# Linear-attention layer stack with an output gate from a routed expert FFN

A Trainium2 kernel in Tile, and a series of changes to it. Each change is traced through the code, then its result is given.

The kernel first normalizes eight batch entries in `enter`, keeping `x_tok`, `res`, `hT` and `zT` as one tile per entry for the whole run, and `route` then picks one expert per entry and gathers its weights by indirect DMA. `attention` and `ffn` are generators: `step` appends a new one to `under_way` and advances every member by one stage, oldest first, so the stages of neighbouring entries interleave. Matmuls and transposes go to PSUM tiles of tag `bank` (four slots of one bank) or `banks2` (two slots of two banks), and the scalar and vector engines move the results to SBUF tiles. Weights of a layer are loaded by `load_layer` into two-slot tags, while `expert_ffn` overwrites `zT[b]` with the gate that `leave` multiplies in before the output DMA. Semaphores and slot waits are derived from the order in which the code reads and writes the tiles.

## The inputs

The reference program's inputs, by name, type and shape:

~~~text
L0_attn_x: float32 [8, 512, 128]
L0_attn_Wq: float32 [8, 128, 128]
L0_attn_bq: float32 [8, 128]
L0_attn_Wk: float32 [8, 128, 128]
L0_attn_bk: float32 [8, 128]
L0_attn_Wv: float32 [8, 128, 128]
L0_attn_bv: float32 [8, 128]
L0_attn_Wo: float32 [8, 128, 128]
L0_attn_bo: float32 [8, 128]
L0_attn_g1: float32 [8, 128]
L0_attn_be1: float32 [8, 128]
L0_attn_g2: float32 [8, 128]
L0_attn_be2: float32 [8, 128]
L0_attn_W1: float32 [8, 128, 512]
L0_attn_c1: float32 [8, 512]
L0_attn_W2: float32 [8, 512, 128]
L0_attn_c2: float32 [8, 128]
L0_attn_gf: float32 [128]
L0_attn_bef: float32 [128]
L0_ffn_ln_g: float32 [128]
L0_ffn_ln_b: float32 [128]
L0_ffn_bn_g: float32 [128]
L0_ffn_bn_b: float32 [128]
L0_ffn_bn_mean: float32 [128]
L0_ffn_bn_var: float32 [128]
L0_ffn_Wr: float32 [128, 8]
L0_ffn_br: float32 [8]
L0_ffn_W_down: float32 [8, 128, 64]
L0_ffn_b_down: float32 [8, 64]
L0_ffn_W_up: float32 [8, 64, 128]
L0_ffn_b_up: float32 [8, 128]
~~~

## The kernel

This version passes the check below.

~~~python
from contextlib import ExitStack
import concourse.bass as bass
import concourse.tile as tile
from concourse import mybir
from concourse._compat import with_exitstack
from concourse.masks import make_identity
F32 = mybir.dt.float32
I32 = mybir.dt.int32
AF = mybir.ActivationFunctionType
ALU = mybir.AluOpType
AX = mybir.AxisListType
PSUM = bass.MemoryType.PSUM
P = 128
LN_EPS = 1e-05
DEN_EPS = 1e-06
@with_exitstack
def linear_attention_stack_gated_by_routed_ffn(
    ctx: ExitStack,
    tc: tile.TileContext,
    x: bass.AP,
    Wq: bass.AP,
    bq: bass.AP,
    Wk: bass.AP,
    bk: bass.AP,
    Wv: bass.AP,
    bv: bass.AP,
    Wo: bass.AP,
    bo: bass.AP,
    g1: bass.AP,
    be1: bass.AP,
    g2: bass.AP,
    be2: bass.AP,
    W1: bass.AP,
    c1: bass.AP,
    W2: bass.AP,
    c2: bass.AP,
    gf: bass.AP,
    bef: bass.AP,
    ln_g: bass.AP,
    ln_b: bass.AP,
    bn_g: bass.AP,
    bn_b: bass.AP,
    bn_mean: bass.AP,
    bn_var: bass.AP,
    Wr: bass.AP,
    br: bass.AP,
    W_down: bass.AP,
    b_down: bass.AP,
    W_up: bass.AP,
    b_up: bass.AP,
    out: bass.AP,
):
    nc = tc.nc
    B, S, D = x.shape
    L = Wq.shape[0]
    F = W1.shape[2]
    E, _, HE = W_down.shape
    H = 16
    DH = D // H
    T = S // P
    FC = F // P
    KVW = D + H
    const = ctx.enter_context(tc.tile_pool(name="const", bufs=1))
    state = ctx.enter_context(tc.tile_pool(name="state", bufs=1))
    wpool = ctx.enter_context(tc.tile_pool(name="weights", bufs=2))
    work = ctx.enter_context(tc.tile_pool(name="work", bufs=3))
    small = ctx.enter_context(tc.tile_pool(name="small", bufs=8))
    ps1 = ctx.enter_context(tc.tile_pool(name="ps1", bufs=4, space=PSUM))
    ps2 = ctx.enter_context(tc.tile_pool(name="ps2", bufs=2, space=PSUM))
    def bank(name):
        return ps1.tile([P, 512], F32, tag="bank", name=name)
    def two_banks(name):
        return ps2.tile([P, T, 256], F32, tag="banks2", name=name)
    x_tok = []
    for b in range(B):
        t = state.tile([P, T, D], F32, tag=f"x{b}", name=f"x{b}")
        nc.sync.dma_start(t, x[b].rearrange("(p t) d -> p t d", t=T))
        x_tok.append(t)
    per_layer = [("bq", bq), ("g1", g1), ("be1", be1), ("g2", g2), ("be2", be2)]
    singles = [
        ("ln_g", ln_g),
        ("ln_b", ln_b),
        ("bn_g", bn_g),
        ("bn_b", bn_b),
        ("bn_mean", bn_mean),
        ("bn_var", bn_var),
    ]
    n_rows = L * len(per_layer) + L * FC + len(singles)
    rows = const.tile([n_rows, P], F32, tag="rows", name="rows")
    at = {}
    r = 0
    for name, v in per_layer:
        nc.scalar.dma_start(rows[r : r + L, :], v)
        at[name] = r
        r += L
    nc.scalar.dma_start(
        rows[r : r + L * FC, :], c1.rearrange("l (c p) -> (l c) p", p=P)
    )
    at["c1"] = r
    r += L * FC
    for name, v in singles:
        nc.scalar.dma_start(rows[r : r + 1, :], v.unsqueeze(0))
        at[name] = r
        r += 1
    def load_layer(l):
        w = {}
        for name, shape in (
            ("q", [P, D]),
            ("kv", [P, 2, D]),
            ("o", [P, D]),
            ("w1", [P, F]),
            ("w2", [P, FC, D]),
            ("vec", [P, 8, D]),
        ):
            w[name] = wpool.tile(shape, F32, tag=f"w_{name}", name=f"w_{name}{l}")
        nc.sync.dma_start(w["q"], Wq[l])
        nc.sync.dma_start(w["kv"][:, 0, :], Wk[l])
        nc.sync.dma_start(w["kv"][:, 1, :], Wv[l])
        vecs = [bk[l], bv[l], g1[l], be1[l], c2[l], g2[l], be2[l]]
        if l + 1 < L:
            vecs.append(bo[l + 1])
        for i, v in enumerate(vecs):
            nc.sync.dma_start(w["vec"][:, i, :], v.partition_broadcast(P))
        nc.sync.dma_start(w["o"], Wo[l])
        nc.sync.dma_start(w["w1"], W1[l])
        nc.sync.dma_start(w["w2"], W2[l].rearrange("(c p) d -> p c d", p=P))
        vec = w["vec"]
        w["bk"], w["bv"] = vec[:, 0, :], vec[:, 1, :]
        w["scale1"], w["shift1"] = vec[:, 2, :], vec[:, 3, :]
        nc.gpsimd.tensor_add(w["shift1"], vec[:, 3, :], vec[:, 4, :])
        w["scale2"], w["shift2"] = vec[:, 5, :], vec[:, 6, :]
        if l + 1 < L:
            nc.gpsimd.tensor_add(w["shift2"], vec[:, 6, :], vec[:, 7, :])
        return w
    layer = load_layer(0)
    ends = const.tile([P, 3, D], F32, tag="ends", name="ends")
    for i, v in enumerate((bo[0], gf, bef)):
        nc.scalar.dma_start(ends[:, i, :], v.partition_broadcast(P))
    wr_sb = const.tile([P, E], F32, tag="wr", name="wr")
    nc.scalar.dma_start(wr_sb, Wr)
    br_sb = const.tile([B, E], F32, tag="br", name="br")
    nc.scalar.dma_start(br_sb, br.partition_broadcast(B))
    ident = const.tile([P, P], F32, tag="ident", name="ident")
    make_identity(nc, ident)
    neg_half = const.tile([P, T], F32, tag="neg_half", name="neg_half")
    nc.gpsimd.memset(neg_half, -0.5)
    ones8 = const.tile([B, P], F32, tag="ones8", name="ones8")
    nc.gpsimd.memset(ones8, 1.0)
    mask = const.tile([P, KVW], F32, tag="mask", name="mask")
    nc.gpsimd.memset(mask, 1.0)
    for view, inner in (
        (mask[:, 0:D].rearrange("p (h m) -> p h m", m=DH), [[0, DH]]),
        (mask[:, D:KVW], []),
    ):
        nc.gpsimd.affine_select(
            out=view,
            in_=view,
            compare_op=ALU.is_ge,
            fill=0.0,
            base=0,
            pattern=[[-DH, H]] + inner,
            channel_multiplier=1,
        )
        nc.gpsimd.affine_select(
            out=view,
            in_=view,
            compare_op=ALU.is_ge,
            fill=0.0,
            base=DH - 1,
            pattern=[[DH, H]] + inner,
            channel_multiplier=-1,
        )
    pick = const.tile([HE, B, P], F32, tag="pick", name="pick")
    nc.gpsimd.memset(pick, 1.0)
    nc.gpsimd.affine_select(
        out=pick,
        in_=pick,
        compare_op=ALU.is_equal,
        fill=0.0,
        base=0,
        pattern=[[-1, B], [0, P]],
        channel_multiplier=1,
    )
    iota_e = const.tile([B, E], F32, tag="iota_e", name="iota_e")
    nc.gpsimd.iota(
        iota_e,
        pattern=[[1, E]],
        base=0,
        channel_multiplier=0,
        allow_small_or_imprecise_dtypes=True,
    )
    iota_p = const.tile([P, 1], F32, tag="iota_p", name="iota_p")
    nc.gpsimd.iota(
        iota_p,
        pattern=[[0, 1]],
        base=0,
        channel_multiplier=1,
        allow_small_or_imprecise_dtypes=True,
    )
    NV = 3
    v_ones = []
    for i in range(NV):
        t = const.tile([P, T, KVW], F32, tag=f"v{i}", name=f"v{i}")
        nc.gpsimd.memset(t[:, :, D:KVW], 1.0)
        v_ones.append(t)
    cols_ps = bank("cols_ps")
    nc.tensor.transpose(cols_ps[:, :n_rows], rows, ident[:n_rows, :n_rows])
    cols = const.tile([P, n_rows], F32, tag="cols", name="cols")
    nc.vector.tensor_copy(cols, cols_ps[:, :n_rows])
    def col(name, i=0):
        return cols[:, at[name] + i : at[name] + i + 1]
    def normalize(dst, src):
        stats = small.tile([P, T, 6], F32, tag="stats", name="stats")
        mv = small.tile([P, T, 2], F32, tag="mv", name="mv")
        for t in range(T):
            nc.vector.bn_stats(stats[:, t, :], src[:, t, :])
        for t in range(T):
            nc.vector.bn_aggr(mv[:, t, :], stats[:, t, :])
        rstd = small.tile([P, T], F32, tag="rstd", name="rstd")
        nc.gpsimd.tensor_scalar_add(rstd, mv[:, :, 1], LN_EPS)
        nc.gpsimd.tensor_tensor(rstd, rstd, neg_half, ALU.pow)
        for t in range(T):
            nc.vector.tensor_scalar(
                dst[:, t, :],
                src[:, t, :],
                mv[:, t, 0:1],
                rstd[:, t : t + 1],
                ALU.subtract,
                ALU.mult,
            )
    def to_features(src, name):
        ps = bank(name)
        for t in range(T):
            nc.tensor.transpose(ps[:, bass.ts(t, P)], src[:, t, :], ident)
        return ps
    def over_tokens(v):
        return v.unsqueeze(1).to_broadcast([P, T, D])
    res = [
        state.tile([P, T, D], F32, tag=f"res{b}", name=f"res{b}") for b in range(B)
    ]
    hT = [state.tile([P, S], F32, tag=f"hT{b}", name=f"hT{b}") for b in range(B)]
    zT = [state.tile([P, S], F32, tag=f"zT{b}", name=f"zT{b}") for b in range(B)]
    gate_tok = [z.rearrange("p (t d) -> p t d", t=T) for z in zT]
    zsum = const.tile([P, B], F32, tag="zsum", name="zsum")
    def enter(b):
        xn = work.tile([P, T, D], F32, tag="xn", name=f"xn{b}")
        normalize(xn, x_tok[b])
        ps = to_features(xn, f"xnT_ps{b}")
        nc.scalar.copy(hT[b], ps)
        nc.gpsimd.tensor_tensor(res[b], xn, over_tokens(ends[:, 0, :]), ALU.add)
        zn = work.tile([P, T, D], F32, tag="zn", name=f"zn{b}")
        normalize(zn, xn)
        ps = to_features(zn, f"znT_ps{b}")
        nc.scalar.activation(
            zT[b],
            ps,
            AF.Identity,
            bias=col("ln_b"),
            scale=col("ln_g"),
            accum_out=zsum[:, b : b + 1],
        )
    def route():
        bn_scale = const.tile([P, 1], F32, tag="bn_scale", name="bn_scale")
        nc.gpsimd.tensor_scalar_add(bn_scale, col("bn_var"), LN_EPS)
        nc.gpsimd.tensor_tensor(bn_scale, bn_scale, neg_half[:, 0:1], ALU.pow)
        z_bn = const.tile([P, B], F32, tag="z_bn", name="z_bn")
        nc.vector.tensor_scalar(
            z_bn, zsum, 1.0 / S, col("bn_mean"), ALU.mult, ALU.subtract
        )
        nc.vector.tensor_scalar(z_bn, z_bn, bn_scale, col("bn_g"), ALU.mult, ALU.mult)
        nc.vector.tensor_scalar(z_bn, z_bn, col("bn_b"), None, ALU.add)
        ps = bank("logits_ps")
        nc.tensor.matmul(ps[:B, :E], lhsT=z_bn, rhs=wr_sb, start=True, stop=True)
        prob = const.tile([B, E], F32, tag="prob", name="prob")
        nc.vector.tensor_tensor(prob, ps[:B, :E], br_sb, ALU.add)
        neg_max = const.tile([B, 1], F32, tag="neg_max", name="neg_max")
        nc.vector.tensor_reduce(neg_max, prob, AX.X, ALU.max, negate=True)
        total = const.tile([B, 1], F32, tag="total", name="total")
        nc.scalar.activation(prob, prob, AF.Exp, bias=neg_max, accum_out=total)
        nc.vector.reciprocal(total, total)
        nc.vector.tensor_scalar(prob, prob, total, None, ALU.mult)
        top = const.tile([B, 1], F32, tag="top", name="top")
        nc.vector.tensor_reduce(top, prob, AX.X, ALU.max)
        order = const.tile([B, E], F32, tag="order", name="order")
        nc.vector.tensor_scalar(
            order, prob, top, float(-E), ALU.is_equal, ALU.mult
        )
        nc.vector.tensor_tensor(order, order, iota_e, ALU.add)
        expert = const.tile([B, 1], F32, tag="expert", name="expert")
        nc.vector.tensor_reduce(expert, order, AX.X, ALU.min)
        nc.vector.tensor_scalar(
            expert, expert, float(E), float(E - 1), ALU.add, ALU.min
        )
        expert_i = const.tile([B, 1], I32, tag="expert_i", name="expert_i")
        nc.vector.tensor_copy(expert_i, expert)
        diag = const.tile([B, 2, B], F32, tag="diag", name="diag")
        nc.vector.tensor_scalar(diag[:, 0, :], ident[:B, :B], expert, None, ALU.mult)
        nc.vector.tensor_scalar(diag[:, 1, :], ident[:B, :B], top, None, ALU.mult)
        ps = bank("spread_ps")
        nc.tensor.matmul(
            ps[:, : 2 * B],
            lhsT=ones8,
            rhs=diag.rearrange("k a b -> k (a b)"),
            start=True,
            stop=True,
        )
        spread = const.tile([P, 2, B], F32, tag="spread", name="spread")
        nc.vector.tensor_copy(spread.rearrange("p a b -> p (a b)"), ps[:, : 2 * B])
        index_f = const.tile([P, 2, B], F32, tag="index_f", name="index_f")
        index = const.tile([P, 2, B], I32, tag="index", name="index")
        for i, n in enumerate((D, HE)):
            nc.vector.tensor_scalar(
                index_f[:, i, :], spread[:, 0, :], float(n), iota_p, ALU.mult, ALU.add
            )
        nc.vector.tensor_copy(index, index_f)
        down = const.tile([P, B, HE], F32, tag="down", name="down")
        up = const.tile([HE, B, D], F32, tag="up", name="up")
        down_rows = W_down.rearrange("e d h -> (e d) h")
        up_rows = W_up.rearrange("e h d -> (e h) d")
        for b in range(B):
            nc.gpsimd.indirect_dma_start(
                out=down[:, b, :],
                out_offset=None,
                in_=down_rows,
                in_offset=bass.IndirectOffsetOnAxis(ap=index[:, 0, b : b + 1], axis=0),
            )
            nc.gpsimd.indirect_dma_start(
                out=up[:, b, :],
                out_offset=None,
                in_=up_rows,
                in_offset=bass.IndirectOffsetOnAxis(
                    ap=index[:HE, 1, b : b + 1], axis=0
                ),
            )
        bd = const.tile([B, HE], F32, tag="bd", name="bd")
        nc.gpsimd.indirect_dma_start(
            out=bd,
            out_offset=None,
            in_=b_down,
            in_offset=bass.IndirectOffsetOnAxis(ap=expert_i, axis=0),
        )
        bu = const.tile([HE, D], F32, tag="bu", name="bu")
        nc.vector.memset(bu, 0.0)
        nc.gpsimd.indirect_dma_start(
            out=bu[:B, :],
            out_offset=None,
            in_=b_up,
            in_offset=bass.IndirectOffsetOnAxis(ap=expert_i, axis=0),
        )
        ps = bank("bdT_ps")
        nc.tensor.transpose(ps[:HE, :B], bd, ident[:B, :B])
        bdT = const.tile([HE, B], F32, tag="bdT", name="bdT")
        nc.vector.tensor_copy(bdT, ps[:HE, :B])
        return down, up, bdT, bu, spread[:, 1, :]
    def expert_ffn(b, down, up, bdT, bu, gate):
        ps = bank(f"down_ps{b}")
        nc.tensor.matmul(ps[:HE, :], lhsT=down[:, b, :], rhs=zT[b], start=True, stop=True)
        hid = work.tile([HE, S], F32, tag="hid", name=f"hid{b}")
        nc.scalar.activation(hid, ps[:HE, :], AF.Relu, bias=bdT[:, b : b + 1])
        ps = bank(f"up_ps{b}")
        for t in range(T):
            o = ps[:, bass.ts(t, P)]
            nc.tensor.matmul(
                o, lhsT=hid[:, bass.ts(t, P)], rhs=up[:, b, :], start=True, stop=False
            )
            nc.tensor.matmul(o, lhsT=pick[:, b, :], rhs=bu, start=False, stop=True)
        nc.scalar.activation(
            zT[b],
            ps,
            AF.Silu,
            scale=gate[:, b : b + 1],
        )
    def attention(l, b, w):
        q_ps = bank(f"q_ps{l}_{b}")
        nc.tensor.matmul(q_ps, lhsT=w["q"], rhs=hT[b], start=True, stop=True)
        kv_ps = two_banks(f"kv_ps{l}_{b}")
        for t in range(T):
            nc.tensor.matmul(
                kv_ps[:, t, :],
                lhsT=hT[b][:, bass.ts(t, P)],
                rhs=w["kv"].rearrange("p a d -> p (a d)"),
                start=True,
                stop=True,
            )
        q_phi = work.tile([P, S], F32, tag="q_phi", name=f"q_phi{l}_{b}")
        q_neg = work.tile([P, S], F32, tag="q_neg", name=f"q_neg{l}_{b}")
        nc.scalar.activation(q_phi, q_ps, AF.Identity, bias=col("bq", l))
        nc.vector.tensor_scalar(q_neg, q_phi, 0.0, None, ALU.min)
        nc.scalar.activation(q_neg, q_neg, AF.Exp)
        nc.vector.tensor_scalar(q_phi, q_phi, 0.0, 1.0, ALU.max, ALU.add)
        nc.vector.scalar_tensor_tensor(q_phi, q_neg, -1.0, q_phi, ALU.add, ALU.add)
        k_phi = work.tile([P, T, D], F32, tag="k_phi", name=f"k_phi{l}_{b}")
        k_neg = work.tile([P, T, D], F32, tag="k_neg", name=f"k_neg{l}_{b}")
        v_sb = v_ones[(l * B + b) % NV]
        nc.vector.tensor_tensor(k_phi, kv_ps[:, :, 0:D], over_tokens(w["bk"]), ALU.add)
        nc.vector.tensor_tensor(
            v_sb[:, :, 0:D], kv_ps[:, :, D : 2 * D], over_tokens(w["bv"]), ALU.add
        )
        nc.vector.tensor_scalar(k_neg, k_phi, 0.0, None, ALU.min)
        nc.scalar.activation(k_neg, k_neg, AF.Exp)
        nc.vector.tensor_scalar(k_phi, k_phi, 0.0, 1.0, ALU.max, ALU.add)
        nc.vector.scalar_tensor_tensor(k_phi, k_neg, -1.0, k_phi, ALU.add, ALU.add)
        yield
        state_ps = bank(f"state_ps{l}_{b}")
        for t in range(T):
            nc.tensor.matmul(
                state_ps[:, :KVW],
                lhsT=k_phi[:, t, :],
                rhs=v_sb[:, t, :],
                start=(t == 0),
                stop=(t == T - 1),
            )
        heads = work.tile([P, KVW], F32, tag="heads", name=f"heads{l}_{b}")
        nc.vector.tensor_tensor(heads, state_ps[:, :KVW], mask, ALU.mult)
        yield
        num_ps = two_banks(f"num_ps{l}_{b}")
        for t in range(T):
            nc.tensor.matmul(
                num_ps[:, t, :KVW],
                lhsT=q_phi[:, bass.ts(t, P)],
                rhs=heads,
                start=True,
                stop=True,
            )
        z = small.tile([P, T, H], F32, tag="z", name=f"z{l}_{b}")
        nc.vector.tensor_scalar(z, num_ps[:, :, D:KVW], DEN_EPS, None, ALU.add)
        nc.vector.reciprocal(z, z)
        att = work.tile([P, T, D], F32, tag="att", name=f"att{l}_{b}")
        nc.vector.tensor_tensor(
            att.rearrange("p t (h m) -> p t h m", m=DH),
            num_ps[:, :, 0:D].rearrange("p t (h m) -> p t h m", m=DH),
            z.unsqueeze(3).to_broadcast([P, T, H, DH]),
            ALU.mult,
        )
        yield
        attT_ps = to_features(att, f"attT_ps{l}_{b}")
        attT = work.tile([P, S], F32, tag="attT", name=f"attT{l}_{b}")
        nc.scalar.copy(attT, attT_ps)
        yield
        o_ps = bank(f"o_ps{l}_{b}")
        for t in range(T):
            nc.tensor.matmul(
                o_ps[:, bass.ts(t, P)],
                lhsT=attT[:, bass.ts(t, P)],
                rhs=w["o"],
                start=True,
                stop=True,
            )
        rsum = work.tile([P, T, D], F32, tag="rsum", name=f"rsum{l}_{b}")
        nc.vector.tensor_tensor(
            rsum, o_ps.rearrange("p (t d) -> p t d", t=T), res[b], ALU.add
        )
        n1 = work.tile([P, T, D], F32, tag="n1", name=f"n1_{l}_{b}")
        normalize(n1, rsum)
        yield
        n1T_ps = to_features(n1, f"n1T_ps{l}_{b}")
        nc.scalar.activation(
            hT[b], n1T_ps, AF.Identity, bias=col("be1", l), scale=col("g1", l)
        )
        nc.gpsimd.tensor_tensor(res[b], n1, over_tokens(w["scale1"]), ALU.mult)
        nc.gpsimd.tensor_tensor(res[b], res[b], over_tokens(w["shift1"]), ALU.add)
    def ffn(l, b, w):
        u = work.tile([P, FC, S], F32, tag="u", name=f"u{l}_{b}", bufs=2)
        for c in range(FC):
            u_ps = bank(f"u_ps{l}_{b}_{c}")
            nc.tensor.matmul(
                u_ps, lhsT=w["w1"][:, bass.ts(c, P)], rhs=hT[b], start=True, stop=True
            )
            nc.scalar.activation(
                u[:, c, :], u_ps, AF.Gelu, bias=col("c1", l * FC + c)
            )
        yield
        y_ps = bank(f"y_ps{l}_{b}")
        for t in range(T):
            for c in range(FC):
                nc.tensor.matmul(
                    y_ps[:, bass.ts(t, P)],
                    lhsT=u[:, c, bass.ts(t, P)],
                    rhs=w["w2"][:, c, :],
                    start=(c == 0),
                    stop=(c == FC - 1),
                )
        rsum = work.tile([P, T, D], F32, tag="rsum", name=f"rsum2_{l}_{b}")
        nc.vector.tensor_tensor(
            rsum, y_ps.rearrange("p (t d) -> p t d", t=T), res[b], ALU.add
        )
        n2 = work.tile([P, T, D], F32, tag="n2", name=f"n2_{l}_{b}")
        normalize(n2, rsum)
        yield
        if l + 1 < L:
            n2T_ps = to_features(n2, f"n2T_ps{l}_{b}")
            nc.scalar.activation(
                hT[b], n2T_ps, AF.Identity, bias=col("be2", l), scale=col("g2", l)
            )
        nc.gpsimd.tensor_tensor(res[b], n2, over_tokens(w["scale2"]), ALU.mult)
        nc.gpsimd.tensor_tensor(res[b], res[b], over_tokens(w["shift2"]), ALU.add)
        if l + 1 == L:
            yield
            leave(b)
    def leave(b):
        s = work.tile([P, T, D], F32, tag="xn", name=f"s{b}")
        normalize(s, res[b])
        nc.gpsimd.tensor_tensor(s, s, over_tokens(ends[:, 1, :]), ALU.mult)
        nc.gpsimd.tensor_tensor(s, s, over_tokens(ends[:, 2, :]), ALU.add)
        nc.vector.tensor_tensor(s, s, gate_tok[b], ALU.mult)
        nc.vector.tensor_tensor(s, s, x_tok[b], ALU.add)
        nc.sync.dma_start(out[b].rearrange("(p t) d -> p t d", t=T), s)
    under_way = []
    def step(new=None):
        if new is not None:
            under_way.append(new)
        for stages in list(under_way):
            if next(stages, under_way) is under_way:
                under_way.remove(stages)
    for b in range(B):
        enter(b)
    routed = route()
    for l in range(L):
        for b in range(B):
            step(attention(l, b, layer))
        if l == 0:
            for b in range(B):
                expert_ffn(b, *routed)
        following = load_layer(l + 1) if l + 1 < L else None
        for b in range(B):
            step(ffn(l, b, layer))
        layer = following
    while under_way:
        step()
_PREFIXED = [
    ("L0_attn_", "x Wq bq Wk bk Wv bv Wo bo g1 be1 g2 be2 W1 c1 W2 c2 gf bef"),
    (
        "L0_ffn_",
        "ln_g ln_b bn_g bn_b bn_mean bn_var Wr br W_down b_down W_up b_up",
    ),
]
_INS = [prefix + name for prefix, names in _PREFIXED for name in names.split()]
_OUTS = [((8, 512, 128), "float32")]
def kernel(**inputs):
    import numpy as _np
    import concourse.bacc as _bacc
    import concourse.tile as _tile
    from concourse import mybir as _mybir
    from concourse.bass_utils import run_bass_kernel_spmd as _run
    nc = _bacc.Bacc("TRN2", target_bir_lowering=False, num_devices=1)
    arrays, args = {}, []
    for name in _INS:
        a = _np.ascontiguousarray(inputs[name])
        arrays[f"in_{name}_dram"] = a
        args.append(
            nc.dram_tensor(
                f"in_{name}_dram", a.shape, _mybir.dt.from_np(a.dtype), kind="ExternalInput"
            ).ap()
        )
    for i, (shape, dtype) in enumerate(_OUTS):
        dt = _mybir.dt.from_np(_np.dtype(dtype))
        args.append(nc.dram_tensor(f"out_{i}_dram", shape, dt, kind="ExternalOutput").ap())
    with _tile.TileContext(nc) as tc:
        linear_attention_stack_gated_by_routed_ffn(tc, *args)
    r = _run(nc, [arrays], core_ids=[0])
    got = tuple(r.results[0][f"out_{i}_dram"] for i in range(len(_OUTS)))
    return got[0]
~~~

## The check

Each version is built for the chip and then run in the instruction-level simulator with its race detector on. The run must end, and the outputs must be finite and agree with the reference within bounds. A version can fail by a data race (a PSUM bank conflict among them), a semaphore race, a deadlock, NaN or inf, wrong values, a read of memory that it has not written, or a refusal by the build. The simulator fills memory that was never written with NaN and refuses most reads of bytes that still belong to an earlier tile. Tile gives a tile its slot at its first write; tiles of one tag take their slots in the order in which the code first writes them, while other ready work may be reordered; a deadlock over slots is found when the kernel is built.

## Change 1, to the kernel above

~~~diff
--- before.py
+++ after.py
@@ -269,6 +269,7 @@
         )
         nc.vector.tensor_scalar(z_bn, z_bn, bn_scale, col("bn_g"), ALU.mult, ALU.mult)
         nc.vector.tensor_scalar(z_bn, z_bn, col("bn_b"), None, ALU.add)
+        yield
         ps = bank("logits_ps")
         nc.tensor.matmul(ps[:B, :E], lhsT=z_bn, rhs=wr_sb, start=True, stop=True)
         prob = const.tile([B, E], F32, tag="prob", name="prob")
@@ -293,6 +294,7 @@
         )
         expert_i = const.tile([B, 1], I32, tag="expert_i", name="expert_i")
         nc.vector.tensor_copy(expert_i, expert)
+        yield
         diag = const.tile([B, 2, B], F32, tag="diag", name="diag")
         nc.vector.tensor_scalar(diag[:, 0, :], ident[:B, :B], expert, None, ALU.mult)
         nc.vector.tensor_scalar(diag[:, 1, :], ident[:B, :B], top, None, ALU.mult)
@@ -347,11 +349,14 @@
             in_=b_up,
             in_offset=bass.IndirectOffsetOnAxis(ap=expert_i, axis=0),
         )
+        for _ in range(B):
+            yield
         ps = bank("bdT_ps")
         nc.tensor.transpose(ps[:HE, :B], bd, ident[:B, :B])
         bdT = const.tile([HE, B], F32, tag="bdT", name="bdT")
         nc.vector.tensor_copy(bdT, ps[:HE, :B])
-        return down, up, bdT, bu, spread[:, 1, :]
+        for b in range(B):
+            expert_ffn(b, down, up, bdT, bu, spread[:, 1, :])
     def expert_ffn(b, down, up, bdT, bu, gate):
         ps = bank(f"down_ps{b}")
         nc.tensor.matmul(ps[:HE, :], lhsT=down[:, b, :], rhs=zT[b], start=True, stop=True)
@@ -518,9 +523,6 @@
     for l in range(L):
         for b in range(B):
             step(attention(l, b, layer))
-        if l == 0:
-            for b in range(B):
-                expert_ffn(b, *routed)
         following = load_layer(l + 1) if l + 1 < L else None
         for b in range(B):
             step(ffn(l, b, layer))
~~~

The change turns `route` into a generator with yields, moves the `expert_ffn` calls to its end, and deletes the `expert_ffn` loop for `l == 0`, while `routed = route()` stays. Two things are to be checked: whether the generator held in `routed` is advanced through all its stages, and whether `gate_tok[b]` holds the `Silu` output of `expert_ffn` when `leave(b)` reads it.

`yield` now stands in the body of `route`, so `routed = route()` binds a generator object and executes none of its lines. Generators are advanced at `next(stages, under_way)` inside `step`, which walks `under_way`; the members of that list are the arguments of `step(attention(l, b, layer))` and `step(ffn(l, b, layer))`. The object in `routed` is outside the list, and the loop that unpacked `*routed` is deleted. Zero stages of `route` are taken.

`gate_tok[b]` is a view of `zT[b]`. `enter(b)` writes `zT[b]` with `AF.Identity`, scaled by `ln_g` and shifted by `ln_b`, with features on partitions and the 512 tokens on columns. The `AF.Silu` write belongs to `expert_ffn`, whose eight calls now sit at the end of `route` and are never reached. At `nc.vector.tensor_tensor(s, s, gate_tok[b], ALU.mult)` the tile holds finite layer-norm output, transposed against the token-major `s`. The product uses the wrong factor, so `out` receives finite but wrong values.

Verdict: it gives wrong values.

Result: the version gave wrong values.

~~~text
output 0 (8, 512, 128): relative error 1.798e+00 (under 2e-2 is asked for); farthest at (4, 224, 0): 99.39019775390625 for -9.299234390258789
~~~

## Change 2, to the kernel above

~~~diff
--- before.py
+++ after.py
@@ -436,7 +436,6 @@
         attT_ps = to_features(att, f"attT_ps{l}_{b}")
         attT = work.tile([P, S], F32, tag="attT", name=f"attT{l}_{b}")
         nc.scalar.copy(attT, attT_ps)
-        yield
         o_ps = bank(f"o_ps{l}_{b}")
         for t in range(T):
             nc.tensor.matmul(
@@ -452,7 +451,6 @@
         )
         n1 = work.tile([P, T, D], F32, tag="n1", name=f"n1_{l}_{b}")
         normalize(n1, rsum)
-        yield
         n1T_ps = to_features(n1, f"n1T_ps{l}_{b}")
         nc.scalar.activation(
             hT[b], n1T_ps, AF.Identity, bias=col("be1", l), scale=col("g1", l)
@@ -469,7 +467,6 @@
             nc.scalar.activation(
                 u[:, c, :], u_ps, AF.Gelu, bias=col("c1", l * FC + c)
             )
-        yield
         y_ps = bank(f"y_ps{l}_{b}")
         for t in range(T):
             for c in range(FC):
~~~

The change removes three yields, so that `attention` runs from `attT` through its last writes of `hT[b]` and `res[b]` in one stage, and `ffn` runs from `u` through `n2` in one stage. Two things are to be checked: whether each `hT[b]` is written before the `ffn` or `attention` that reads it, and whether each `bank` tile's last reader precedes the write that reuses its slot.

Count the `step` calls from 0: in layer l, `attention` of b enters at call 16l + b and `ffn` at 16l + 8 + b. Three yields remain in `attention`, so its fourth stage writes `hT[b]` at 16l + b + 3, ahead of the `u_ps` matmuls at 16l + 8 + b. `ffn` keeps the yield after `n2`; it writes `hT[b]` at 16l + 9 + b, and the next layer reads it for `q_ps` and `kv_ps` at 16l + 16 + b. Dependencies follow this code order.

Tag `bank` has four slots. `attT_ps` is read by `nc.scalar.copy(attT, attT_ps)` before `o_ps` is written, `o_ps` by the `rsum` add before `n1T_ps`, each `u_ps` by its Gelu before the next `u_ps`, and `y_ps` by its `rsum` add. `q_ps`, `state_ps`, `n1T_ps` and `n2T_ps` are read before their stages end. A tile takes the slot of an earlier tile, whose last reader already stands above it, so every slot wait points backward.

Verdict: it passes the check.

Result: the version passed the check.

## Change 3, to the kernel above

~~~diff
--- before.py
+++ after.py
@@ -486,7 +486,6 @@
         )
         n2 = work.tile([P, T, D], F32, tag="n2", name=f"n2_{l}_{b}")
         normalize(n2, rsum)
-        yield
         if l + 1 < L:
             n2T_ps = to_features(n2, f"n2T_ps{l}_{b}")
             nc.scalar.activation(
~~~

The change removes the yield after `normalize(n2, rsum)`, so `ffn` transposes `n2` and updates `hT[b]` and `res[b]` in the stage that computes `n2`. Two things are to be checked: whether every `u_ps` matmul that reads the old `hT[b]` precedes its overwrite, and whether the `bank` slots for `y_ps` and `n2T_ps` can be granted in the order written.

`ffn` still yields after its loop over `FC`, and all `u_ps` matmuls, the readers of the old `hT[b]`, stand in front of that yield. Counting `step` calls from 0, `ffn` of layer l and entry b enters at call 16l + 8 + b and runs those matmuls there. The activation into `hT[b]` belongs to the next stage, call 16l + 9 + b. The same layer's `q_ps` and `kv_ps` matmuls read `hT[b]` at 16l + b, and the next layer's read it at 16l + 16 + b. The overwrite lies after every old reader and before every new one.

Tag `bank` has four slots. In the merged stage `y_ps` is filled by T × FC matmuls and read by the add that writes `rsum`; `normalize(n2, rsum)` works in SBUF; only then is `n2T_ps` first written, and its activation reads it in the same stage. Other generators interleave at yields, and each `bank` tile's readers stand before the yield that ends its stage. A grant therefore waits only for readers above it, and no circle forms.

Verdict: it passes the check.

Result: the version passed the check.

## Change 4, on top of change 3

~~~diff
--- before.py
+++ after.py
@@ -412,7 +412,6 @@
             )
         heads = work.tile([P, KVW], F32, tag="heads", name=f"heads{l}_{b}")
         nc.vector.tensor_tensor(heads, state_ps[:, :KVW], mask, ALU.mult)
-        yield
         num_ps = two_banks(f"num_ps{l}_{b}")
         for t in range(T):
             nc.tensor.matmul(
@@ -432,7 +431,6 @@
             z.unsqueeze(3).to_broadcast([P, T, H, DH]),
             ALU.mult,
         )
-        yield
         attT_ps = to_features(att, f"attT_ps{l}_{b}")
         attT = work.tile([P, S], F32, tag="attT", name=f"attT{l}_{b}")
         nc.scalar.copy(attT, attT_ps)
@@ -486,6 +484,7 @@
         )
         n2 = work.tile([P, T, D], F32, tag="n2", name=f"n2_{l}_{b}")
         normalize(n2, rsum)
+        yield
         if l + 1 < L:
             n2T_ps = to_features(n2, f"n2T_ps{l}_{b}")
             nc.scalar.activation(
~~~

The change removes the yields after `heads` and `att`, merging three `attention` stages into one, and restores the yield after `normalize(n2, rsum)` in `ffn`. Two things are to be checked: whether the `banks2` slots for `kv_ps` and `num_ps` are released before the tiles that reuse them are written, and whether `ffn` writes `hT[b]` before the next layer's `attention` reads it.

`ps2` has two slots for tag `banks2`, each T × 256 × 4 = 4096 bytes. `kv_ps` is written in the first stage and read there by the two `nc.vector.tensor_tensor` adds into `k_phi` and `v_sb`. `num_ps` is written in the merged second stage and read there by the `tensor_scalar` into `z` and the multiply into `att`. `step` advances the oldest generator first, so the first writes run `num_ps` of b − 1, `kv_ps` of b, `num_ps` of b, `kv_ps` of b + 1. Each tile takes the slot of an earlier tile, whose readers stand above it in the code.

`attention` now has four stages and `ffn` three, plus the one for `leave` in the last layer. Counting `step` calls from 0, `attention` writes `hT[b]` at 16l + b + 3 and `ffn` reads it at 16l + 8 + b. With the yield restored, `ffn` writes `hT[b]` at 16l + 10 + b, and the next layer's `q_ps` and `kv_ps` matmuls read it at 16l + 16 + b. Six calls separate write and read.

Verdict: it passes the check.

Result: the version passed the check.

## Change 5, to the kernel above

~~~diff
--- before.py
+++ after.py
@@ -269,6 +269,7 @@
         )
         nc.vector.tensor_scalar(z_bn, z_bn, bn_scale, col("bn_g"), ALU.mult, ALU.mult)
         nc.vector.tensor_scalar(z_bn, z_bn, col("bn_b"), None, ALU.add)
+        yield
         ps = bank("logits_ps")
         nc.tensor.matmul(ps[:B, :E], lhsT=z_bn, rhs=wr_sb, start=True, stop=True)
         prob = const.tile([B, E], F32, tag="prob", name="prob")
@@ -293,6 +294,7 @@
         )
         expert_i = const.tile([B, 1], I32, tag="expert_i", name="expert_i")
         nc.vector.tensor_copy(expert_i, expert)
+        yield
         diag = const.tile([B, 2, B], F32, tag="diag", name="diag")
         nc.vector.tensor_scalar(diag[:, 0, :], ident[:B, :B], expert, None, ALU.mult)
         nc.vector.tensor_scalar(diag[:, 1, :], ident[:B, :B], top, None, ALU.mult)
@@ -351,7 +353,8 @@
         nc.tensor.transpose(ps[:HE, :B], bd, ident[:B, :B])
         bdT = const.tile([HE, B], F32, tag="bdT", name="bdT")
         nc.vector.tensor_copy(bdT, ps[:HE, :B])
-        return down, up, bdT, bu, spread[:, 1, :]
+        for b in range(B):
+            expert_ffn(b, down, up, bdT, bu, spread[:, 1, :])
     def expert_ffn(b, down, up, bdT, bu, gate):
         ps = bank(f"down_ps{b}")
         nc.tensor.matmul(ps[:HE, :], lhsT=down[:, b, :], rhs=zT[b], start=True, stop=True)
@@ -514,13 +517,10 @@
                 under_way.remove(stages)
     for b in range(B):
         enter(b)
-    routed = route()
+    under_way.append(route())
     for l in range(L):
         for b in range(B):
             step(attention(l, b, layer))
-        if l == 0:
-            for b in range(B):
-                expert_ffn(b, *routed)
         following = load_layer(l + 1) if l + 1 < L else None
         for b in range(B):
             step(ffn(l, b, layer))
~~~

The change makes `route` a generator with two yields, ends it with the `expert_ffn` calls, and appends it to `under_way` so that `step` interleaves it with attention. Two things are to be checked: whether `route` reaches its last `expert_ffn` call before `leave(b)` reads `gate_tok[b]`, and whether `z_bn`, `expert`, `top` and `expert_i` keep their values across the yields.

`under_way.append(route())` stands in front of the layer loop, so `route` is the first member that each `step` call advances until it ends. Two yields make three stages, taken at calls 0, 1 and 2 counted from 0; the eight `expert_ffn` calls run in call 2. In the last layer `ffn` yields after `u`, after `n2` and before `leave(b)`, so `leave(b)` runs at call 16(L − 1) + 8 + b + 3, which is 11 or more. The `AF.Silu` write to `zT[b]`, which `gate_tok[b]` views, precedes that read in the code, and the dependency tracking orders the two.

`z_bn`, `expert`, `top` and `expert_i` come from `const`, each under its own tag with one buffer, and `route` allocates each once. The logits matmul reads `z_bn` after the first yield; `diag` takes `expert` and `top`, and the bias gathers take `expert_i`, after the second. The generator frame keeps the Python names. `logits_ps` is read by the `prob` add before the second yield, so no `bank` slot is held over a yield either.

Verdict: it passes the check.

Result: the version passed the check.

## Change 6, on top of change 5

~~~diff
--- before.py
+++ after.py
@@ -269,7 +269,6 @@
         )
         nc.vector.tensor_scalar(z_bn, z_bn, bn_scale, col("bn_g"), ALU.mult, ALU.mult)
         nc.vector.tensor_scalar(z_bn, z_bn, col("bn_b"), None, ALU.add)
-        yield
         ps = bank("logits_ps")
         nc.tensor.matmul(ps[:B, :E], lhsT=z_bn, rhs=wr_sb, start=True, stop=True)
         prob = const.tile([B, E], F32, tag="prob", name="prob")
@@ -294,7 +293,6 @@
         )
         expert_i = const.tile([B, 1], I32, tag="expert_i", name="expert_i")
         nc.vector.tensor_copy(expert_i, expert)
-        yield
         diag = const.tile([B, 2, B], F32, tag="diag", name="diag")
         nc.vector.tensor_scalar(diag[:, 0, :], ident[:B, :B], expert, None, ALU.mult)
         nc.vector.tensor_scalar(diag[:, 1, :], ident[:B, :B], top, None, ALU.mult)
@@ -349,6 +347,8 @@
             in_=b_up,
             in_offset=bass.IndirectOffsetOnAxis(ap=expert_i, axis=0),
         )
+        for _ in range(B):
+            yield
         ps = bank("bdT_ps")
         nc.tensor.transpose(ps[:HE, :B], bd, ident[:B, :B])
         bdT = const.tile([HE, B], F32, tag="bdT", name="bdT")
~~~

The change removes the two yields inside `route` and adds `B` yields between the indirect loads and the `bdT` transpose, so `expert_ffn` runs in a later step. Two things are to be checked: whether `route` resumes and finishes `expert_ffn` before `leave(b)` reads `gate_tok[b]`, and whether `down`, `up`, `bd`, `bu` and `spread` keep their contents across the added yields.

The output shape gives B = 8, so `for _ in range(B):` yields eight times and `route` has nine stages. It is the first member of `under_way`, and `step` calls 0 to 8 advance it: call 0 traces everything through the indirect loads, and call 8, `step(ffn(l, b, layer))` with l = 0 and b = 0, traces the `bdT` transpose and all eight `expert_ffn` calls. `leave(b)` is the fourth stage of the last layer's `ffn`, at call 16(L − 1) + 11 + b, which is 11 or more. The `AF.Silu` write into `zT[b]` therefore precedes the read of `gate_tok[b]`.

`down`, `up`, `bd`, `bu` and `spread` are `const` tiles, each with its own tag, one buffer and one allocation. The attention stages traced in between write `hT[b]`, `res[b]`, the `v_ones` tiles and slots of `work`, `small` and PSUM, so the five tiles keep their bytes. `spread_ps` is copied to `spread` before the first yield, leaving no `bank` slot held. The matmuls of `expert_ffn` wait for the gathers through tracked dependencies.

Verdict: it passes the check.

Result: the version passed the check.
